# Rescheduled output tiles inside the attention loop and tail, earlier tanh issue, and an earlier PSUM release in the softmax normalisation

A Trainium2 kernel in raw Bass for eight cores, reviewed for correctness before it was run.

## The reference

~~~python
import numpy as np
import jax
import jax.numpy as jnp
def _softmax(x, axis=-1):
    return jax.nn.softmax(x, axis=axis)
def _gelu(x):
    return jax.nn.gelu(x, approximate=True)
def _silu(x):
    return jax.nn.silu(x)
def _sigmoid(x):
    return jax.nn.sigmoid(x)
def _layernorm(x, axis=-1, eps=1e-5):
    m = jnp.mean(x, axis=axis, keepdims=True)
    v = jnp.var(x, axis=axis, keepdims=True)
    return (x - m) / jnp.sqrt(v + eps)
def _scatter_add(tgt, idx, src, axis=0):
    return tgt.at[idx].add(src)
def _segment_sum(src, seg, n):
    return jax.ops.segment_sum(src, seg, n)
kernel_name = 'mk_recurrent_d1_jaxref_4096_8bd208'
def setup_inputs(seed: int = 0):
    np.random.seed(seed)
    _w = jnp.asarray
    def _L0_attn_setup():
        import jax, jax.numpy as jnp
        import numpy as np
        D_MODEL = 4096
        NUM_HEADS = 32
        HEAD_DIM = D_MODEL // NUM_HEADS
        Q_LAT = 12
        KV_LAT = 4
        B, S = (2, 2048)
        key = jax.random.key(seed)
        ks = jax.random.split(key, 6)
        sc = lambda fan_in: 1.0 / np.sqrt(fan_in)
        return {'x': jax.random.normal(ks[0], (B, S, D_MODEL), jnp.float32), 'Wq_d': jax.random.normal(ks[1], (D_MODEL, Q_LAT), jnp.float32) * sc(D_MODEL), 'bq_d': jnp.zeros((Q_LAT,), jnp.float32), 'W_qk': jax.random.normal(ks[2], (Q_LAT, NUM_HEADS * KV_LAT), jnp.float32) * sc(Q_LAT), 'b_qk': jnp.zeros((NUM_HEADS * KV_LAT,), jnp.float32), 'Wkv_d': jax.random.normal(ks[3], (D_MODEL, KV_LAT), jnp.float32) * sc(D_MODEL), 'bkv_d': jnp.zeros((KV_LAT,), jnp.float32), 'Wv_u': jax.random.normal(ks[4], (KV_LAT, NUM_HEADS * HEAD_DIM), jnp.float32) * sc(KV_LAT), 'bv_u': jnp.zeros((NUM_HEADS * HEAD_DIM,), jnp.float32), 'Wo': jax.random.normal(ks[5], (NUM_HEADS * HEAD_DIM, D_MODEL), jnp.float32) * sc(NUM_HEADS * HEAD_DIM), 'bo': jnp.zeros((D_MODEL,), jnp.float32)}
    _L0_attn_in = _L0_attn_setup()
    def _L0_ffn_setup():
        import jax, jax.numpy as jnp
        import numpy as np
        N_EXPERTS = 28
        TOP_K = 2
        RANK = 8
        LORA_ALPHA = 16
        SCALING = LORA_ALPHA / RANK
        TEMP = 1.0
        key = jax.random.key(seed)
        ks = jax.random.split(key, 5)
        B, S, D_IN, D_OUT = (4, 2048, 4096, 4096)
        x = jax.random.normal(ks[0], (B, S, D_IN), dtype=jnp.float32)
        base_W = jax.random.normal(ks[1], (D_OUT, D_IN), dtype=jnp.float32) * (1.0 / np.sqrt(D_IN))
        gate_W = jax.random.normal(ks[2], (N_EXPERTS, D_IN), dtype=jnp.float32) * (1.0 / np.sqrt(D_IN))
        lora_A = jax.random.normal(ks[3], (N_EXPERTS, RANK, D_IN), dtype=jnp.float32) * (1.0 / np.sqrt(D_IN))
        lora_B = jax.random.normal(ks[4], (N_EXPERTS, D_OUT, RANK), dtype=jnp.float32) * 0.01
        return {'x': x, 'base_W': base_W, 'gate_W': gate_W, 'lora_A': lora_A, 'lora_B': lora_B}
    _L0_ffn_in = _L0_ffn_setup()
    _d = {
        "L0_attn_x": _L0_attn_in["x"],
        "L0_attn_Wq_d": _L0_attn_in["Wq_d"],
        "L0_attn_bq_d": _L0_attn_in["bq_d"],
        "L0_attn_W_qk": _L0_attn_in["W_qk"],
        "L0_attn_b_qk": _L0_attn_in["b_qk"],
        "L0_attn_Wkv_d": _L0_attn_in["Wkv_d"],
        "L0_attn_bkv_d": _L0_attn_in["bkv_d"],
        "L0_attn_Wv_u": _L0_attn_in["Wv_u"],
        "L0_attn_bv_u": _L0_attn_in["bv_u"],
        "L0_attn_Wo": _L0_attn_in["Wo"],
        "L0_attn_bo": _L0_attn_in["bo"],
        "L0_ffn_base_W": _L0_ffn_in["base_W"],
        "L0_ffn_gate_W": _L0_ffn_in["gate_W"],
        "L0_ffn_lora_A": _L0_ffn_in["lora_A"],
        "L0_ffn_lora_B": _L0_ffn_in["lora_B"],
    }
    _x0 = _d["L0_attn_x"]
    _d["L0_attn_x"] = jax.random.normal(jax.random.fold_in(jax.random.key(seed), 1), (4, 2048, 4096), dtype=_x0.dtype)
    del _x0
    return _d
def reference(L0_attn_x, L0_attn_Wq_d, L0_attn_bq_d, L0_attn_W_qk, L0_attn_b_qk, L0_attn_Wkv_d, L0_attn_bkv_d, L0_attn_Wv_u, L0_attn_bv_u, L0_attn_Wo, L0_attn_bo, L0_ffn_base_W, L0_ffn_gate_W, L0_ffn_lora_A, L0_ffn_lora_B):
    def _L0_attn_ref(x, Wq_d, bq_d, W_qk, b_qk, Wkv_d, bkv_d, Wv_u, bv_u, Wo, bo):
        import jax, jax.numpy as jnp
        import numpy as np
        D_MODEL = 4096
        NUM_HEADS = 32
        HEAD_DIM = D_MODEL // NUM_HEADS
        Q_LAT = 12
        KV_LAT = 4
        B, S = (2, 2048)
        b, s, _ = x.shape
        C_q = x @ Wq_d + bq_d
        C_kv = x @ Wkv_d + bkv_d
        q = (C_q @ W_qk + b_qk).reshape(b, s, NUM_HEADS, KV_LAT)
        scores = jnp.einsum('bqhd,bkd->bhqk', q, C_kv) / jnp.sqrt(jnp.asarray(KV_LAT, x.dtype))
        attn = jax.nn.softmax(scores, axis=-1)
        V = (C_kv @ Wv_u + bv_u).reshape(b, s, NUM_HEADS, HEAD_DIM)
        out = jnp.einsum('bhqk,bkhd->bqhd', attn, V).reshape(b, s, NUM_HEADS * HEAD_DIM)
        return out @ Wo + bo
    def _L0_ffn_ref(x, base_W, gate_W, lora_A, lora_B):
        import jax, jax.numpy as jnp
        import numpy as np
        N_EXPERTS = 28
        TOP_K = 2
        RANK = 8
        LORA_ALPHA = 16
        SCALING = LORA_ALPHA / RANK
        TEMP = 1.0
        B, S, D_in = x.shape
        xf = x.reshape(B * S, D_in)
        base = xf @ base_W.T
        logits = xf @ gate_W.T
        top_vals, top_idx = jax.lax.top_k(logits, TOP_K)
        top_probs = jax.nn.softmax(top_vals / TEMP, axis=-1)
        N = xf.shape[0]
        gate_full = jnp.zeros((N, N_EXPERTS), dtype=xf.dtype).at[jnp.arange(N)[:, None], top_idx].add(top_probs)
        h = jnp.einsum('nd,erd->ner', xf, lora_A)
        h = h * (gate_full * SCALING)[:, :, None]
        lora_out = jnp.einsum('ner,eor->no', h, lora_B)
        out = base + lora_out
        return out.reshape(B, S, -1)
    x = L0_attn_x
    xn = _layernorm(x, axis=-1)
    s = _L0_attn_ref(xn, L0_attn_Wq_d, L0_attn_bq_d, L0_attn_W_qk, L0_attn_b_qk, L0_attn_Wkv_d, L0_attn_bkv_d, L0_attn_Wv_u, L0_attn_bv_u, L0_attn_Wo, L0_attn_bo)
    g = _silu(_L0_ffn_ref(xn, L0_ffn_base_W, L0_ffn_gate_W, L0_ffn_lora_A, L0_ffn_lora_B))
    x = x + s * g
    return x
~~~

## The kernel before

This version passed the check below.

Parts that the change does not touch are left out, as marked.

~~~python
import math
from contextlib import ExitStack
import numpy as np
import concourse.bass as bass
import concourse.mybir as mybir
from concourse.bass_utils import run_bass_kernel_spmd
F32 = mybir.dt.float32
BF16 = mybir.dt.bfloat16
F16 = mybir.dt.float16
AF = mybir.ActivationFunctionType
ALU = mybir.AluOpType
AX = mybir.AxisListType
FULL_CFG = dict(D=4096, T=1024, H=32, DH=128, QL=12, KL=4, E=28, R=8)
def build(cfg):
    D, T, H, DH = cfg["D"], cfg["T"], cfg["H"], cfg["DH"]
    QL, KL, E, R = cfg["QL"], cfg["KL"], cfg["E"], cfg["R"]
    KT = D // 128
    NT = T // 128
    ER = E * R
    N1 = 128
    N2 = ER - N1
    CH = 512
    EPS = 1e-5
    NLA = ER + E
    NKI = KT + 2
    XR, SQR = 12, 4
    PR = 5
    F1S = 26
    STEPS = 256
    UA, UT = 4, 52
    def step(u):
        return u // 128, (u // 64) % 2, (u // 16) % 4, u % 16
    ffn_at = [[] for _ in range(STEPS)]
    for g in range(STEPS // 16):
        for i, (s0, n) in enumerate(((0, 5), (5, 5), (10, 6))):
            lo = 0
            for k in range(n):
                hi = -(-NKI * (k + 1) // n)
                ffn_at[16 * g + s0 + k].append((UA + 3 * g + i, lo, hi))
                lo = hi
    unit_end = {blk[-1][0]: u for u, blk in enumerate(ffn_at)}
    extra_at = [[] for _ in range(STEPS)]
    ends = sorted(unit_end.values())
    extra_at[6].append(("k", 0, 0))
    m_step = ends[2:2 + KT]
    for m in range(KT):
        extra_at[m_step[m]].append(("m", m, 0))
    for ph in range(3):
        extra_at[64 * (ph + 1) + 3].append(("d", ph, 0))
    for n in range(13):
        at = max(133 + 7 * n, unit_end.get(4 * n + 2, 0) + 3)
        extra_at[min(u for u in ends if u >= at and u not in (193, 194, 195))].append(("f", n, 0))
    tail = [(UT + i, []) for i in range(2 * KT - UT)]
    tail[0][1].extend([("d", 3, 0), ("f", 0, 1)])
    for i, fs in ((1, ((1, 1), (2, 1))), (2, ((3, 1), (4, 1))), (3, ((5, 1), (6, 1))), (4, ((7, 1), (8, 1))),
                  (5, ((9, 1), (10, 1))), (6, ((11, 1), (12, 1))), (7, ((13, 0), (13, 1))), (8, ((14, 0),)),
                  (9, ((14, 1),)), (10, ((15, 0),)), (11, ((15, 1),))):
        tail[i][1].extend([("f", n, c) for n, c in fs])
    order = []
    for u in range(STEPS):
        order += [("s", u, 0), ("s", u, 1)] + extra_at[u]
    for _, ex in tail:
        order += ex
    pair = {e: i for i, e in enumerate(order)}
    finals = [e for e in order if e[0] == "f"]
    fin_no = {e: i for i, e in enumerate(finals)}
    NB = sum(e[0] == "f" for u in range(STEPS) for e in extra_at[u])
    def xbuf(i):
        return (i % 2, i // 2) if i < NB else (2 + (i - NB) % 5, (i - NB) // 5)
    nc = bass.Bass("TRN2", target_bir_lowering=False)
    dx = nc.dram_tensor("xT_own", [128, KT * T], F32, kind="ExternalInput")
    dxo = nc.dram_tensor("xT_oth", [128, KT * T], F32, kind="ExternalInput")
    dlatc = nc.dram_tensor("latc", [128, KT * 16], F32, kind="ExternalInput")
    dla = nc.dram_tensor("la", [128, KT * NLA], F32, kind="ExternalInput")
    dwqk = nc.dram_tensor("wqkz", [32, 8 * 128], F32, kind="ExternalInput")
    dwvu = nc.dram_tensor("wvuz", [128, H * 32], F32, kind="ExternalInput")
    dbias = nc.dram_tensor("biasv", [128, 1], F32, kind="ExternalInput")
    dbqk = nc.dram_tensor("bqkv", [128, 8], F32, kind="ExternalInput")
    dbo = nc.dram_tensor("bo", [128, KT], F32, kind="ExternalInput")
    dsel2 = nc.dram_tensor("sel2", [128, 128], F32, kind="ExternalInput")
    dsel8 = nc.dram_tensor("sel8", [32, 8], F32, kind="ExternalInput")
    did = nc.dram_tensor("idm", [128, 128], F32, kind="ExternalInput")
    dwo = nc.dram_tensor("wol", [KT, 128, 16 * 256], F32, kind="ExternalInput")
    dbw = nc.dram_tensor("bwl", [KT, 128, NKI * 128], F32, kind="ExternalInput")
    dout = nc.dram_tensor("outT", [KT, 128, T], F32, kind="ExternalOutput")
    es = ExitStack()
    with es:
        sbw = lambda st_, name, shape, dt: st_.enter_context(nc.sbuf_tensor(name, shape, dt))
        sbuf = lambda name, shape, dt: sbw(es, name, shape, dt)
        xb = sbuf("xb", [128, KT * T], BF16)
        bwr = sbuf("bwr", [128, 2 * NKI * 128], BF16)
        q1 = sbuf("q1", [128, 8 * CH], BF16)
        ckv4 = sbuf("ckv4", [128, 2 * T], BF16)
        kaug = sbuf("kaug", [128, 16 * 56], BF16)
        rstd = sbuf("rstd", [128, T], F32)
        hg1 = sbuf("hg1", [128, T], BF16)
        hg2 = sbuf("hg2", [128, T], BF16)
        wvuz = sbuf("wvuz_b", [128, H * 32], BF16)
        id_f = sbuf("id_f", [128, 128], F32)
# ... lines 100 to 109 left out
        boh = sbuf("boh", [128, KT], F32)
        f0a = sbuf("f0a", [128, 2 * CH], F16)
        f1a = sbuf("f1a", [128, 2 * CH], F16)
        es_q = ExitStack()
        q0 = sbw(es_q, "q0", [128, 8 * CH], BF16)
        es_q.close()
        es_xr = ExitStack()
        xr = [sbw(es_xr, "xr%d" % i, [128, 2 * CH], F32) for i in range(2)]
        es1 = ExitStack()
        latw = sbw(es1, "latw", [128, KT * 128], BF16)
# ... lines 120 to 135 left out
        mrow = sbw(es1, "mrow", [128, 6 * NT], F32)
        es1.close()
        es_tail = ExitStack()
        xr += [sbw(es_tail, "xr%d" % i, [128, 2 * CH], F32) for i in range(2, 6)]
        tbuf2 = sbw(es_tail, "tbuf2", [128, 2 * CH], F32)
        xr += [sbw(es_tail, "xr6", [128, 2 * CH], F32)]
        es_tail.close()
        es2 = ExitStack()
        wor = sbw(es2, "wor", [128, 2 * 16 * 256], BF16)
        pbuf = sbw(es2, "pbuf", [128, PR * 2 * CH], BF16)
        abuf = sbw(es2, "abuf", [128, 2 * T], BF16)
        f0b = sbw(es2, "f0b", [128, 14 * CH], F16)
        f1b = sbw(es2, "f1b", [128, (F1S - 2) * CH], F16)
        mbuf = sbw(es2, "mbuf", [128, 2 * D], BF16)
        tbuf = sbw(es2, "tbuf", [128, 2 * CH], F32)
        es2.close()
        es_xr.close()
        arena = es.enter_context(nc.psum_tensor("arena", [128, 8 * CH], F32))
        sem = lambda name: es.enter_context(nc.semaphore(name))
        d_small, d_latc, d_la, d_cst = sem("d_small"), sem("d_latc"), sem("d_la"), sem("d_cst")
        d_x = [sem("d_x%d" % i) for i in range(8)]
        d_xo = [sem("d_xo%d" % i) for i in range(XR)]
        d_bw = [sem("d_bw0"), sem("d_bw1")]
        d_wo = [sem("d_wo0"), sem("d_wo1")]
        d_xr = [sem("d_xr%d" % i) for i in range(7)]
        d_out = [sem("d_out%d" % i) for i in range(7)]
        p_cs, p_mean, p_st, p_lora, p_tr = sem("p_cs"), sem("p_mean"), sem("p_st"), sem("p_lora"), sem("p_tr")
        p_sto, p_q, p_gx, p_ka, p_ffn = sem("p_sto"), sem("p_q"), sem("p_gx"), sem("p_ka"), sem("p_ffn")
        p_sc, p_av, p_m, p_d, p_f = sem("p_sc"), sem("p_av"), sem("p_m"), sem("p_d"), sem("p_f")
        a_sq, a_sqo, a_mean, a_msq, a_ln = sem("a_sq"), sem("a_sqo"), sem("a_mean"), sem("a_msq"), sem("a_ln")
        a_rstd, a_h, a_gexp, a_q, a_exp = sem("a_rstd"), sem("a_h"), sem("a_gexp"), sem("a_q"), sem("a_exp")
        a_th = sem("a_th")
        v_one, v_latw, v_cst, v_lat, v_var = sem("v_one"), sem("v_latw"), sem("v_cst"), sem("v_lat"), sem("v_var")
        v_cen, v_ck, v_lg, v_top, v_gdel = sem("v_cen"), sem("v_ck"), sem("v_lg"), sem("v_top"), sem("v_gdel")
        v_gtx, v_hg, v_ka, v_f, v_cko = sem("v_gtx"), sem("v_hg"), sem("v_ka"), sem("v_f"), sem("v_cko")
        v_lato, v_m, v_nd, v_rec, v_a = sem("v_lato"), sem("v_m"), sem("v_nd"), sem("v_rec"), sem("v_a")
        v_w, v_u, v_o = sem("v_w"), sem("v_u"), sem("v_o")
        def bank(k, n=1):
            return arena[:, k * CH:(k + n) * CH]
        def tok(c):
            return slice(c * CH, (c + 1) * CH)
        def ktile(buf, kt, n):
            return buf[:, kt * n:(kt + 1) * n]
        def fslot(mo, c, n=1):
            s = mo % (F1S if c else 16)
            lo, hi = (f1a, f1b) if c else (f0a, f0b)
            return lo[:, s * CH:(s + n) * CH] if s < 2 else hi[:, (s - 2) * CH:(s - 2 + n) * CH]
        def pslot(u, half):
            e = (2 * u + half) % PR
            return pbuf[:, e * 2 * CH:(e + 1) * 2 * CH]
        def qslot(c, hf, i2):
            return (q1 if c else q0)[:, (hf * 4 + i2) * CH:(hf * 4 + i2 + 1) * CH]
        def mslot(m):
            return mbuf[:, (m % 2) * D + (m // 2) * 256:(m % 2) * D + (m // 2 + 1) * 256]
        def tb(i):
            return tbuf if i < NB or (i - NB) % 2 == 0 else tbuf2
        def tb_last(i):
            return None if i == 0 or i == NB + 1 else i - 1 if i <= NB else i - 2
        def x_load(g, kt):
            g.dma_start(out=ktile(xb, kt, T), in_=dx.ap()[:, kt * T:(kt + 1) * T]).then_inc(d_x[kt % 8], 16)
        def bw_load(g, mo):
            g.dma_start(out=ktile(bwr, mo % 2, NKI * 128), in_=dbw.ap()[mo]).then_inc(d_bw[mo % 2], 16)
        def wo_load(g, m):
            g.dma_start(out=ktile(wor, m % 2, 16 * 256), in_=dwo.ap()[m]).then_inc(d_wo[m % 2], 16)
        def prog_gpsimd(g):
            g.dma_start(out=latc[:, :], in_=dlatc.ap()).then_inc(d_latc, 16)
            for kt in range(KT):
                if kt >= 8:
                    g.wait_ge(d_x[kt % 8], 16 * (kt // 8))
                x_load(g, kt)
            for i in range(4):
                w = KT // 4 * NLA
                g.dma_start(out=la[:, i * w:(i + 1) * w], in_=dla.ap()[:, i * w:(i + 1) * w]).then_inc(d_la, 16)
# ... lines 209 to 225 left out
            wo_load(g, 1)
            used = [(-1, 0, 3)] + [(unit_end[2 * mo - 3], 0, mo) for mo in range(4, UT // 2)]
            used += [(m_step[m - 2], 1, m) for m in range(2, KT)]
            used += [(unit_end.get(2 * mo - 3, STEPS + mo), 0, mo) for mo in range(UT // 2, KT)]
            for _, what, n in sorted(used):
                if what == 0:
                    g.wait_ge(p_ffn, 2 * n - 2)
                    bw_load(g, n)
                else:
                    g.wait_ge(p_m, n - 1)
                    wo_load(g, n)
        def ffn_mm(t, unit, ki, k):
            mo, c = divmod(unit, 2)
            w = ktile(bwr, mo % 2, NKI * 128)[:, ki * 128:(ki + 1) * 128]
            if ki < KT:
                x = ktile(xb, ki, T)[:, tok(c)]
            elif ki == KT:
                x = hg1[:, tok(c)]
            else:
                w, x = w[0:N2], hg2[0:N2, tok(c)]
            return t.matmul(bank(k), w, x, start=(ki == 0), stop=(ki == NKI - 1), skip_group_check=True)
        def ffn_block(t, unit, lo, hi):
            mo = unit // 2
            if lo == 0:
                t.wait_ge(d_bw[mo % 2], 16 * (mo // 2 + 1))
                t.wait_ge(v_f, unit)
            for ki in range(lo, hi):
                mm = ffn_mm(t, unit, ki, 7)
            if hi == NKI:
                mm.then_inc(p_ffn, 1)
        def pair_free(t, e):
            i = pair[e]
            if i < 3:
                if i == 0:
                    t.wait_ge(a_q, 16)
                elif i == 1:
                    t.wait_ge(v_f, 3)
                else:
                    t.wait_ge(v_lato, 2)
                return
            kind, n, h = order[i - 3]
            if kind == "s":
                t.wait_ge(a_exp, 2 * n + h + 1)
            elif kind == "k":
                t.wait_ge(v_ka, 2)
            elif kind == "m":
                t.wait_ge(v_m, n + 1)
            elif kind == "d":
                t.wait_ge(v_rec, n + 1)
            else:
                t.wait_ge(v_u, 2 * fin_no[order[i - 3]] + 2)
        def pair_bank(e, b):
            return bank(2 * (pair[e] % 3) + b)
        def extra_mms(t, e):
            kind, n, c = e
            if kind == "k":
                t.wait_ge(v_cko, 4)
                pair_free(t, e)
                for kt in range(8):
                    mm = t.matmul(pair_bank(e, 0)[:, kt * 8:(kt + 1) * 8], ckv4[0:32, T + kt * 128:T + (kt + 1) * 128],
                                  sel8[:, :], start=True, stop=True, skip_group_check=True)
                mm.then_inc(p_ka, 1)
            elif kind == "m":
                t.wait_ge(d_wo[n % 2], 16 * (n // 2 + 1))
                if n == 0:
                    t.wait_ge(d_cst, 16 * 4)
                pair_free(t, e)
                for i2 in range(4):
                    for j in range(4):
                        h = (n % 2) * 16 + i2 * 4 + j
                        mm = t.matmul(pair_bank(e, 0)[32 * j:32 * j + 32, 0:256], wvuz[:, h * 32:(h + 1) * 32],
                                      ktile(wor, n % 2, 16 * 256)[:, (i2 * 4 + j) * 256:(i2 * 4 + j + 1) * 256],
                                      start=(i2 == 0), stop=(i2 == 3), skip_group_check=True)
                mm.then_inc(p_m, 1)
            elif kind == "d":
                t.wait_ge(v_nd, n + 1)
                pair_free(t, e)
                t.matmul(pair_bank(e, 0), sel2[:, :], tbuf[:, 0:CH], start=True, stop=True,
                         skip_group_check=True).then_inc(p_d, 1)
            else:
                t.wait_ge(v_a, 2 * c + 2)
                t.wait_ge(v_m, 2 * n + 2)
                pair_free(t, e)
                for b in range(2):
                    for hf in range(2):
                        mm = t.matmul(pair_bank(e, b), mbuf[:, hf * D + (2 * n + b) * 128:hf * D + (2 * n + b + 1) * 128],
                                      abuf[:, hf * T + c * CH:hf * T + (c + 1) * CH],
                                      start=(hf == 0), stop=(hf == 1), skip_group_check=True)
                mm.then_inc(p_f, 1)
# ... lines 315 to 327 left out
        def av(t, u):
# ... lines 329 to 332 left out
            if u == 8:
                t.wait_ge(v_ka, 2)
            if first and u > 0:
                t.wait_ge(v_nd, u // 64)
            t.wait_ge(a_exp, 2 * u + 2)
            for j in range(4):
                mm = t.matmul(bank(6)[32 * j:32 * j + 32, :], kaug[:, kt * 56 + 24 - 8 * i2:kt * 56 + 56 - 8 * i2],
                              pslot(u, j // 2)[:, (j % 2) * CH:(j % 2 + 1) * CH],
                              start=first, stop=last, skip_group_check=True)
            mm.then_inc(p_av, 1)
        def prog_tensor(t):
# ... lines 344 to 382 left out
            units_late = [(un, ki, k) for un, k in ((0, 7), (1, 2), (2, 3)) for ki in (KT, KT + 1)]
            units_late += [(3, ki, 7) for ki in range(NKI)]
            t.wait_ge(a_h, 1)
            done = 0
            for o in range(KT):
                if o < 18:
                    upto = -(-len(units) * (o + 1) // 18)
                    for un, ki, k in units[done:upto]:
                        if un == 2 and ki == 0:
                            t.wait_ge(d_bw[1], 16)
                        ffn_mm(t, un, ki, k)
                    done = upto
                else:
                    if o == 18:
                        t.wait_ge(v_hg, 4)
                        done = 0
                    upto = -(-len(units_late) * (o - 17) // 18)
                    for un, ki, k in units_late[done:upto]:
                        if un == 3 and ki == 0:
                            t.wait_ge(v_f, 1)
                        mm = ffn_mm(t, un, ki, k)
                        if ki == NKI - 1:
                            mm.then_inc(p_ffn, 1)
                    done = upto
                if o == 1:
# ... lines 408 to 411 left out
                    mm.then_inc(p_tr, 1)
                if o >= 2 and (o - 2) % 3 == 0 and o < 26:
                    n = (o - 2) // 3
                    if n == 0:
# ... lines 416 to 418 left out
                        t.wait_ge(v_lg, 1)
                    else:
                        t.wait_ge(a_q, 2 * n)
                    for c in range(2):
# ... lines 423 to 425 left out
                if o in (9, 11, 13, 15):
                    n = (o - 9) // 2
                    blk, c = divmod(n, 2)
                    if n == 0:
                        t.wait_ge(v_gtx, 1)
                    else:
                        t.wait_ge(v_hg, n)
                    w = (N1, N2)[blk]
                    for i in range(4):
                        tt = 4 * c + i
                        mm = t.matmul(bank(6)[0:w, i * 128:(i + 1) * 128],
                                      gtx[:, tt * ER + blk * N1:tt * ER + blk * N1 + w], id_b[:, :],
                                      start=True, stop=True, skip_group_check=True)
                    mm.then_inc(p_gx, 1)
                if o == 19:
                    for kt in range(8):
                        mm = t.matmul(bank(6)[:, kt * 8:(kt + 1) * 8], ckv4[0:32, kt * 128:(kt + 1) * 128], sel8[:, :],
                                      start=True, stop=True, skip_group_check=True)
                    mm.then_inc(p_ka, 1)
                if o == 0:
                    t.wait_ge(v_lat, 1)
                t.wait_ge(d_xo[o % XR], 16 * (o // XR + 1))
                t.wait_ge(a_sqo, o + 1)
                for c in range(2):
                    xo = ktile(xst, o % XR, T)[:, tok(c)]
                    s0, s1 = o == 0, o == KT - 1
                    t.matmul(bank(4 + c)[0:32, :], onesd[:, 0:32], xo, start=s0, stop=s1, skip_group_check=True)
                    t.matmul(bank(4 + c)[32:64, :], onesd[:, 0:32], ktile(xsq, o % SQR, T)[:, tok(c)], start=s0, stop=s1,
                             skip_group_check=True)
                    mm = t.matmul(bank(4 + c)[64:96, :], ktile(latw, o, 128)[:, 0:32], xo, start=s0, stop=s1,
                                  skip_group_check=True)
                mm.then_inc(p_sto, 1)
            for un, ki, k in units_late[done:]:
                mm = ffn_mm(t, un, ki, k)
            mm.then_inc(p_ffn, 1)
            for u in range(STEPS):
                for unit, lo, hi in ffn_at[u]:
                    ffn_block(t, unit, lo, hi)
                scores(t, u)
                if u >= 2:
                    av(t, u - 2)
                for e in extra_at[u]:
                    extra_mms(t, e)
            ffn_block(t, UT, 0, 10)
            av(t, STEPS - 2)
            ffn_block(t, UT, 10, 20)
            av(t, STEPS - 1)
            for unit, extras in tail:
                ffn_block(t, unit, 20 if unit == UT else 0, NKI)
                for e in extras:
                    extra_mms(t, e)
        def prog_scalar(s):
            for kt in range(KT):
                s.wait_ge(d_x[kt % 8], 16 * (kt // 8 + 1))
                if kt >= SQR:
                    s.wait_ge(p_st, kt - SQR + 1)
                s.activation(ktile(xsq, kt % SQR, T), ktile(xb, kt, T), AF.Square).then_inc(a_sq, 1)
            s.wait_ge(p_mean, 1)
            s.activation(mean_f[:, :], bank(0, 2), AF.Identity).then_inc(a_mean, 1)
            s.wait_ge(a_mean, 1)
            s.activation(var_f[:, :], mean_f[:, :], AF.Square).then_inc(a_msq, 1)
            s.wait_ge(v_var, 1)
            s.activation(var_f[:, :], var_f[:, :], AF.Ln).then_inc(a_ln, 1)
            s.wait_ge(a_ln, 1)
            s.activation(rstd[:, :], var_f[:, :], AF.Exp, scale=-0.5).then_inc(a_rstd, 1)
            def square_oth(o):
                s.wait_ge(d_xo[o % XR], 16 * (o // XR + 1))
                if o < SQR:
                    s.wait_ge(p_st, KT)
                else:
                    s.wait_ge(p_sto, o - SQR + 1)
                s.activation(ktile(xsq, o % SQR, T), ktile(xst, o % XR, T), AF.Square).then_inc(a_sqo, 1)
            for o in range(SQR):
                square_oth(o)
            s.wait_ge(p_lora, 1)
            s.activation(h1_f[:, :], bank(2, 2), AF.Identity).then_inc(a_h, 1)
            s.activation(h2_f[0:N2, :], bank(0, 2)[0:N2], AF.Identity).then_inc(a_h, 1)
            for o in range(SQR, KT):
                if o - SQR == 5:
                    s.wait_ge(v_gdel, 1)
                    s.activation(mrow[:, 5 * NT:6 * NT], mrow[:, 4 * NT:5 * NT], AF.Exp, scale=-1.0).then_inc(a_gexp, 1)
                if o - SQR >= 2 and (o - SQR - 2) % 3 == 0 and o - SQR < 26:
                    n = (o - SQR - 2) // 3
                    s.wait_ge(p_q, n + 1)
                    s.wait_ge(v_cst, 2)
                    for c in range(2):
                        s.activation(qslot(c, n // 4, n % 4), bank(c), AF.Identity, bias=bqkh[:, n:n + 1],
                                     scale=0.5).then_inc(a_q, 1)
                square_oth(o)
            s.wait_ge(p_sto, KT)
            s.wait_ge(p_tr, 1)
            s.activation(lat_f[0:32, :], bank(4, 2)[0:32], AF.Identity).then_inc(a_mean, 1)
            s.wait_ge(a_mean, 2)
            s.activation(var_f[0:32, :], lat_f[0:32, :], AF.Square).then_inc(a_msq, 1)
            s.wait_ge(v_var, 2)
            s.activation(var_f[0:32, :], var_f[0:32, :], AF.Ln).then_inc(a_ln, 1)
            s.wait_ge(a_ln, 2)
            s.activation(var_f[0:32, :], var_f[0:32, :], AF.Exp, scale=-0.5).then_inc(a_rstd, 1)
            def tanh(e):
                i = fin_no[e]
                _, n, c = e
                s.wait_ge(v_f, 2 * (2 * n + 1) + c + 1)
                if tb_last(i) is not None:
                    s.wait_ge(v_o, tb_last(i) + 1)
                s.activation(tb(i)[:, :], fslot(2 * n, c, 2), AF.Tanh, scale=0.5).then_inc(a_th, 1)
            s.wait_ge(p_lora, 1)
            for u in range(STEPS):
                for e in extra_at[u]:
                    if e[0] == "f":
                        if fin_no[e] == 0:
                            s.wait_ge(v_a, 2)
                        elif u >= 193:
                            s.wait_ge(v_a, 3)
                        tanh(e)
                for half in range(2):
                    k = 2 * u + half
                    s.wait_ge(p_sc, k + 1)
                    if k >= PR:
                        s.wait_ge(p_av, (k - PR) // 2 + 1)
                    p = 2 * (pair[("s", u, half)] % 3)
                    s.activation(pslot(u, half), bank(p, 2), AF.Exp).then_inc(a_exp, 1)
            s.wait_ge(v_a, 4)
            for _, extras in tail:
                for e in extras:
                    if e[0] == "f":
                        tanh(e)
        def centre(v, kt):
            v.tensor_tensor(ktile(xb, kt, T), ktile(xb, kt, T), mean_f[:, :], ALU.subtract).then_inc(v_cen, 1)
        def ffn_out(v, unit, k=7):
            mo, c = divmod(unit, 2)
            v.wait_ge(p_ffn, unit + 1)
            v.tensor_tensor(fslot(mo, c), bank(k), rstd[:, tok(c)], ALU.mult).then_inc(v_f, 1)
        def keys_rows(v, n, src):
            kg = kaug.ap().rearrange("p (g c) -> p g c", g=16)
            v.wait_ge(p_ka, n + 1)
            v.tensor_copy(kg[:, 8 * n:8 * n + 8, 24:32], src[:, 0:64].rearrange("p (g c) -> p g c", g=8)).then_inc(v_ka, 1)
        def av_out(v, ph):
            v.wait_ge(p_av, 64 * (ph + 1))
            if ph >= 2:
                v.wait_ge(v_o, NB if ph == 3 else sum(e[0] == "f" for u in range(193) for e in extra_at[u]))
            v.tensor_copy(tbuf[:, 0:CH], bank(6)).then_inc(v_nd, 1)
        def extra_out(v, e):
            kind, n, c = e
            src = bank(2 * (pair[e] % 3))
            if kind == "k":
                keys_rows(v, 1, src)
            elif kind == "m":
                v.wait_ge(p_m, n + 1)
                v.tensor_scalar(mslot(n), src[:, 0:256], 0.5, None, ALU.mult).then_inc(v_m, 1)
            elif kind == "d":
                v.wait_ge(p_d, n + 1)
                v.reciprocal(tbuf[:, CH:2 * CH], src).then_inc(v_rec, 1)
                v.wait_ge(v_rec, n + 1)
                c_, hf = divmod(n, 2)
                v.tensor_tensor(abuf[:, hf * T + c_ * CH:hf * T + (c_ + 1) * CH], tbuf[:, 0:CH], tbuf[:, CH:2 * CH],
                                ALU.mult).then_inc(v_a, 1)
            else:
                i = fin_no[e]
                w = tb(i)
                v.wait_ge(a_th, i + 1)
                v.scalar_tensor_tensor(w[:, :], w[:, :], 1.0, fslot(2 * n, c, 2), ALU.add, ALU.mult).then_inc(v_w, 1)
                v.wait_ge(p_f, i + 1)
                v.wait_ge(v_w, i + 1)
                for b in range(2):
                    wb = w[:, b * CH:(b + 1) * CH]
                    v.scalar_tensor_tensor(wb, bank(2 * (pair[e] % 3) + b), boh[:, 2 * n + b:2 * n + b + 1], wb,
                                           ALU.add, ALU.mult).then_inc(v_u, 1)
                v.wait_ge(v_u, 2 * i + 2)
                k, used = xbuf(i)
                v.wait_ge(d_xr[k], 16 * (used + 1))
                v.tensor_tensor(xr[k][:, :], w[:, :], xr[k][:, :], ALU.add).then_inc(v_o, 1)
        def prog_vector(v):
            v.memset(onesd[:, :], 1.0 / D).then_inc(v_one, 1)
            v.memset(ones8[:, :], 1.0).then_inc(v_one, 1)
            v.memset(latw[:, :], 0.0).then_inc(v_latw, 1)
            v.wait_ge(v_latw, 1)
            v.wait_ge(d_latc, 16)
            lw = latw.ap().rearrange("p (g c) -> p g c", g=KT)
            lc = latc.ap().rearrange("p (g c) -> p g c", g=KT)
            for j in range(4):
                v.tensor_copy(lw[:, :, 32 * j:32 * j + KL], lc[:, :, 0:KL]).then_inc(v_latw, 1)
            v.tensor_copy(lw[:, :, 8:8 + QL], lc[:, :, KL:16]).then_inc(v_latw, 1)
            v.memset(kaug[:, :], 0.0).then_inc(v_cst, 1)
            v.wait_ge(d_small, 16 * 5)
            v.tensor_scalar(bqkh[:, :], bqk[:, :], 0.5, None, ALU.mult).then_inc(v_cst, 1)
            v.tensor_scalar(boh[:, :], bo_f[:, :], 0.5, None, ALU.mult).then_inc(v_cst, 1)
            v.wait_ge(p_cs, 1)
            v.tensor_scalar(ncs[:, :], bank(6)[:, 0:1], -1.0, None, ALU.mult).then_inc(v_cst, 1)
# ... lines 614 to 649 left out
            v.wait_ge(v_top, 7)
            v.reciprocal(row(2), row(4)).then_inc(v_top, 1)
            v.wait_ge(v_top, 8)
            v.tensor_scalar(row(3), row(2), -2.0, 2.0, ALU.mult, ALU.add).then_inc(v_top, 1)
# ... lines 654 to 659 left out
            v.tensor_copy(gtx.ap().rearrange("p (a r) -> p a r", r=R),
                          gtk.ap().unsqueeze(2).to_broadcast([128, NT * E, R])).then_inc(v_gtx, 1)
            v.wait_ge(a_h, 2)
            for n in range(4):
                blk, c = divmod(n, 2)
                hg, hf, w = ((hg1, h1_f, N1), (hg2, h2_f, N2))[blk]
                v.wait_ge(p_gx, n + 1)
                v.tensor_tensor(hg[0:w, tok(c)], bank(6)[0:w], hf[0:w, tok(c)], ALU.mult).then_inc(v_hg, 1)
            ffn_out(v, 0, 7)
            keys_rows(v, 0, bank(6))
            ffn_out(v, 1, 2)
            ffn_out(v, 2, 3)
            v.wait_ge(p_sto, KT)
            v.wait_ge(a_msq, 2)
            v.scalar_tensor_tensor(var_f[0:32, :], bank(4, 2)[32:64], EPS, var_f[0:32, :], ALU.add,
                                   ALU.subtract).then_inc(v_var, 1)
            v.scalar_tensor_tensor(h1_f[0:32, :], lat_f[0:32, :], ncs[0:32, 0:1], bank(4, 2)[64:96], ALU.mult,
                                   ALU.add).then_inc(v_lato, 2)
            v.wait_ge(a_rstd, 2)
            v.wait_ge(v_lato, 2)
            v.tensor_tensor(h1_f[0:32, :], h1_f[0:32, :], var_f[0:32, :], ALU.mult).then_inc(v_lato, 1)
            v.wait_ge(v_lato, 3)
            v.tensor_scalar(ckv4[0:32, T:2 * T], h1_f[0:32, :], biasv[0:32, 0:1], None, ALU.add).then_inc(v_cko, 1)
            for j in range(1, 4):
                v.tensor_scalar(ckv4[32 * j:32 * j + 6, T:2 * T], h1_f[0:6, :], biasv[0:6, 0:1], None,
                                ALU.add).then_inc(v_cko, 1)
            ffn_out(v, 3, 7)
            for u in range(STEPS):
                for unit, lo, hi in ffn_at[u]:
                    if hi == NKI:
                        ffn_out(v, unit)
                if u >= 2 and (u - 2) % 64 == 63:
                    av_out(v, (u - 2) // 64)
                for e in extra_at[u]:
                    extra_out(v, e)
            av_out(v, 3)
            for unit, extras in tail:
                ffn_out(v, unit)
                for e in extras:
                    extra_out(v, e)
        def prog_sync(sy):
            for src, dst in ((did, id_f), (dsel2, sel2), (dbias, biasv), (dbqk, bqk), (dbo, bo_f)):
                sy.dma_start(out=dst[:, :], in_=src.ap()).then_inc(d_small, 16)
            def out_tiles(dram, e):
                _, n, c = e
                return dram.rearrange("m p t -> p m t")[:, 2 * n:2 * n + 2, tok(c)]
            def pair3(i):
                return xr[xbuf(i)[0]].ap().rearrange("p (m t) -> p m t", m=2)
            def res_load(i):
                _, n, c = finals[i]
                k, used = xbuf(i)
                if used > 0:
                    sy.wait_ge(d_out[k], 16 * used)
                sy.dma_start(out=pair3(i), in_=dx.ap().rearrange("p (m t) -> p m t", m=KT)[:, 2 * n:2 * n + 2, tok(c)]
                             ).then_inc(d_xr[k], 16)
            def out_store(i):
                sy.wait_ge(v_o, i + 1)
                sy.dma_start(out=out_tiles(dout.ap(), finals[i]), in_=pair3(i)).then_inc(d_out[xbuf(i)[0]], 16)
            sy.wait_ge(p_sc, STEPS)
            res_load(0)
            res_load(1)
            for i in range(NB):
                out_store(i)
                if i + 2 < NB:
                    res_load(i + 2)
            sy.wait_ge(p_m, KT)
            for i in range(NB, NB + 4):
                res_load(i)
            sy.wait_ge(p_av, STEPS)
            res_load(NB + 4)
            for i in range(NB, len(finals)):
                out_store(i)
                if i >= NB + 2 and i + 3 < len(finals):
                    res_load(i + 3)
            for k in range(7):
                sy.wait_ge(d_out[k], 16 * (1 + max(xbuf(i)[1] for i in range(len(finals)) if xbuf(i)[0] == k)))
        with nc.Block() as block:
            block.gpsimd(prog_gpsimd)
# ... lines 738 to 742 left out
def _host_layouts(cfg, inputs):
    D, T, H, DH = cfg["D"], cfg["T"], cfg["H"], cfg["DH"]
    QL, KL, E, R = cfg["QL"], cfg["KL"], cfg["E"], cfg["R"]
    KT = D // 128
    ER = E * R
    f32 = np.float32
    C = lambda a: np.ascontiguousarray(a, dtype=f32)
# ... lines 750 to 791 left out
def kernel(**inputs):
    cfg = FULL_CFG
    D, T = cfg["D"], cfg["T"]
    KT = D // 128
    x = np.asarray(inputs["L0_attn_x"], dtype=np.float32)
    B, S, _ = x.shape
# ... lines 798 to 802 left out
    for c in range(n_cores):
# ... lines 804 to 806 left out
        m["xT_oth"] = feat(x[b, (1 - q) * T:(2 - q) * T, :])
        in_maps.append(m)
    res = run_bass_kernel_spmd(nc, in_maps, core_ids=list(range(n_cores)))
    out = np.empty((B, S, D), dtype=np.float32)
# ... lines 811 to 815 left out
~~~

## The change

The thirteen final output tiles computed during the attention steps move to fixed quiet steps, away from the steps where an FFN unit or an M product ends. ScalarE issues each tile's tanh one step ahead, so VectorE finds it ready. In the tail, FFN unit 53 is split so that its first twenty matmuls run while VectorE normalises the last phase, and the second-half tiles shift to follow. The denominator is copied from PSUM to SBUF before its reciprocal, and a new semaphore `v_dc` releases the bank pair after the copy.

~~~diff
--- before.py
+++ after.py
@@ -46,22 +46,22 @@
     for m in range(KT):
         extra_at[m_step[m]].append(("m", m, 0))
     for ph in range(3):
         extra_at[64 * (ph + 1) + 3].append(("d", ph, 0))
+    f_step = [u for u in range(136, STEPS) if u % 16 in (7, 12) and not 193 <= u <= 199][:12] + [252]
     for n in range(13):
-        at = max(133 + 7 * n, unit_end.get(4 * n + 2, 0) + 3)
-        extra_at[min(u for u in ends if u >= at and u not in (193, 194, 195))].append(("f", n, 0))
-    tail = [(UT + i, []) for i in range(2 * KT - UT)]
-    tail[0][1].extend([("d", 3, 0), ("f", 0, 1)])
-    for i, fs in ((1, ((1, 1), (2, 1))), (2, ((3, 1), (4, 1))), (3, ((5, 1), (6, 1))), (4, ((7, 1), (8, 1))),
-                  (5, ((9, 1), (10, 1))), (6, ((11, 1), (12, 1))), (7, ((13, 0), (13, 1))), (8, ((14, 0),)),
+        extra_at[f_step[n]].append(("f", n, 0))
+        assert f_step[n] > max(unit_end.get(4 * n + 2, 0), m_step[2 * n + 1]) + 1
+    tail = [(UT, 20, NKI, [("d", 3, 0)]), (UT + 1, 0, 20, [("f", 0, 1)])]
+    for i, fs in ((1, ((1, 1),)), (2, ((2, 1), (3, 1))), (3, ((4, 1), (5, 1))), (4, ((6, 1), (7, 1))),
+                  (5, ((8, 1), (9, 1))), (6, ((10, 1), (11, 1))), (7, ((12, 1), (13, 0))), (8, ((13, 1), (14, 0))),
                   (9, ((14, 1),)), (10, ((15, 0),)), (11, ((15, 1),))):
-        tail[i][1].extend([("f", n, c) for n, c in fs])
+        tail.append((UT + i, 20 if i == 1 else 0, NKI, [("f", n, c) for n, c in fs]))
     order = []
     for u in range(STEPS):
         order += [("s", u, 0), ("s", u, 1)] + extra_at[u]
-    for _, ex in tail:
-        order += ex
+    for blk in tail:
+        order += blk[3]
     pair = {e: i for i, e in enumerate(order)}
     finals = [e for e in order if e[0] == "f"]
     fin_no = {e: i for i, e in enumerate(finals)}
     NB = sum(e[0] == "f" for u in range(STEPS) for e in extra_at[u])
@@ -168,9 +168,9 @@
         v_one, v_latw, v_cst, v_lat, v_var = sem("v_one"), sem("v_latw"), sem("v_cst"), sem("v_lat"), sem("v_var")
         v_cen, v_ck, v_lg, v_top, v_gdel = sem("v_cen"), sem("v_ck"), sem("v_lg"), sem("v_top"), sem("v_gdel")
         v_gtx, v_hg, v_ka, v_f, v_cko = sem("v_gtx"), sem("v_hg"), sem("v_ka"), sem("v_f"), sem("v_cko")
         v_lato, v_m, v_nd, v_rec, v_a = sem("v_lato"), sem("v_m"), sem("v_nd"), sem("v_rec"), sem("v_a")
-        v_w, v_u, v_o = sem("v_w"), sem("v_u"), sem("v_o")
+        v_w, v_u, v_o, v_dc = sem("v_w"), sem("v_u"), sem("v_o"), sem("v_dc")
         def bank(k, n=1):
             return arena[:, k * CH:(k + n) * CH]
         def tok(c):
             return slice(c * CH, (c + 1) * CH)
@@ -270,9 +270,9 @@
                 t.wait_ge(v_ka, 2)
             elif kind == "m":
                 t.wait_ge(v_m, n + 1)
             elif kind == "d":
-                t.wait_ge(v_rec, n + 1)
+                t.wait_ge(v_dc, n + 1)
             else:
                 t.wait_ge(v_u, 2 * fin_no[order[i - 3]] + 2)
         def pair_bank(e, b):
             return bank(2 * (pair[e] % 3) + b)
@@ -469,10 +469,10 @@
             ffn_block(t, UT, 0, 10)
             av(t, STEPS - 2)
             ffn_block(t, UT, 10, 20)
             av(t, STEPS - 1)
-            for unit, extras in tail:
-                ffn_block(t, unit, 20 if unit == UT else 0, NKI)
+            for unit, lo, hi, extras in tail:
+                ffn_block(t, unit, lo, hi)
                 for e in extras:
                     extra_mms(t, e)
         def prog_scalar(s):
             for kt in range(KT):
@@ -529,24 +529,24 @@
                     s.wait_ge(v_o, tb_last(i) + 1)
                 s.activation(tb(i)[:, :], fslot(2 * n, c, 2), AF.Tanh, scale=0.5).then_inc(a_th, 1)
             s.wait_ge(p_lora, 1)
             for u in range(STEPS):
-                for e in extra_at[u]:
-                    if e[0] == "f":
-                        if fin_no[e] == 0:
-                            s.wait_ge(v_a, 2)
-                        elif u >= 193:
-                            s.wait_ge(v_a, 3)
-                        tanh(e)
+                if u + 1 in f_step:
+                    n = f_step.index(u + 1)
+                    if n == 0:
+                        s.wait_ge(v_a, 2)
+                    elif u >= 193:
+                        s.wait_ge(v_a, 3)
+                    tanh(("f", n, 0))
                 for half in range(2):
                     k = 2 * u + half
                     s.wait_ge(p_sc, k + 1)
                     if k >= PR:
                         s.wait_ge(p_av, (k - PR) // 2 + 1)
                     p = 2 * (pair[("s", u, half)] % 3)
                     s.activation(pslot(u, half), bank(p, 2), AF.Exp).then_inc(a_exp, 1)
             s.wait_ge(v_a, 4)
-            for _, extras in tail:
+            for _, _, _, extras in tail:
                 for e in extras:
                     if e[0] == "f":
                         tanh(e)
         def centre(v, kt):
@@ -573,9 +573,11 @@
                 v.wait_ge(p_m, n + 1)
                 v.tensor_scalar(mslot(n), src[:, 0:256], 0.5, None, ALU.mult).then_inc(v_m, 1)
             elif kind == "d":
                 v.wait_ge(p_d, n + 1)
-                v.reciprocal(tbuf[:, CH:2 * CH], src).then_inc(v_rec, 1)
+                v.tensor_copy(tbuf[:, CH:2 * CH], src).then_inc(v_dc, 1)
+                v.wait_ge(v_dc, n + 1)
+                v.reciprocal(tbuf[:, CH:2 * CH], tbuf[:, CH:2 * CH]).then_inc(v_rec, 1)
                 v.wait_ge(v_rec, n + 1)
                 c_, hf = divmod(n, 2)
                 v.tensor_tensor(abuf[:, hf * T + c_ * CH:hf * T + (c_ + 1) * CH], tbuf[:, 0:CH], tbuf[:, CH:2 * CH],
                                 ALU.mult).then_inc(v_a, 1)
@@ -692,10 +694,11 @@
                     av_out(v, (u - 2) // 64)
                 for e in extra_at[u]:
                     extra_out(v, e)
             av_out(v, 3)
-            for unit, extras in tail:
-                ffn_out(v, unit)
+            for unit, _, hi, extras in tail:
+                if hi == NKI:
+                    ffn_out(v, unit)
                 for e in extras:
                     extra_out(v, e)
         def prog_sync(sy):
             for src, dst in ((did, id_f), (dsel2, sel2), (dbias, biasv), (dbqk, bqk), (dbo, bo_f)):
~~~

## The check

The check is the build for the chip, then a run in the instruction-level simulator with its race detector on. The run must end, and the outputs must be finite and agree with the reference within bounds. The ways it can end:

A. it passes
B. a data race: two accesses to the same memory (SBUF, PSUM or DRAM) that nothing orders, a PSUM bank conflict among them
C. a semaphore race: a wait that different increments can meet, or an increment or clear that is not ordered with a wait and can change what the wait sees
D. deadlock or hang: instructions wait on each other for ever, whether the build finds the cycle, the simulator stops, or the run times out
E. NaN or inf turns up in an output or on the way
F. wrong values: finite, but they differ from the reference by more than the check allows
G. a read of memory that was never written or still holds another tile's data, or an access out of bounds
H. the build refuses the kernel: no space, an operand or instruction that the hardware rules do not allow, or a check of the builder such as low-precision accumulation
I. the chip stops the program with an error

## The review, before the run

**Schedule.** `f_step` evaluates to 140, 151, 156, 167, 172, 183, 188, 204, 215, 220, 231, 236, 252. That is thirteen distinct steps, so `NB` stays 13. The tightest assert is n=12: unit 50 ends at 249 and 252 > 250. No f step shares a step with an m (residues 4, 9, 15), a d (67, 131, 195) or the k. The tail lists (0..12,1), (13,0), (13,1), (14,0), (14,1), (15,0), (15,1) once each, in the old order. `fin_no`, `xbuf` and the `d_out` totals therefore still agree.

**tbuf, the place that deserves the least trust.** It serves the tanh tiles and the d normalisation.
- Tile 0's tanh now runs at u=139 behind `s.wait_ge(v_a, 2)`, and d1 is at step 131.
- `av_out(2)` at step 193 waits for `v_o` to reach the count of f steps below 193, which is 7. Those are 140 through 188.
- The next tanh is for step 204, issued at u=203. The test `u >= 193` holds there, so it waits `v_a` 3.
- The last in-loop tanh is issued at u=251, and `av_out(3)` waits `v_o` 13. The first tail tanh waits `v_a` 4 and `v_o` 13.
- Every other in-loop tanh waits `v_o >= i`, so the previous tile has left `tbuf`.

**Deadlock from the earlier tanh.** At u = f_step−1 ScalarE stops before exp(u). It needs `v_f` 4n+3, from a unit ending at or before f_step−2. It also needs `v_o` i, from a tile at least five steps before f_step. TensorE reaches both with exps already issued. VectorE's `a_th` wait needs nothing later than exp(f_step−2). No cycle.

**Bank pairs.** `pair` is rebuilt from `order`, and TensorE issues in the same order. The f at 252 is released to s(254,0) by `v_u` 26. In the tail, d3 waits on s(254,1), f(0,1) on s(255,0), f(1,1) on s(255,1), f(2,1) on d3 through `v_dc` 4, and f(3,1) on f(0,1) through `v_u` 28. All of these arrive earlier in the VectorE program.

**v_dc.** There is one increment per d, on VectorE only. The copy is the only reader of that pair, so releasing on it is sound. `v.wait_ge(v_dc, n + 1)` orders the copy before the in-place reciprocal, and the existing `v_rec` wait orders the multiply. The copy writes `tbuf[:, CH:2*CH]`, while TensorE's d matmul reads only the first half.

**Split unit 53.** The (0,20) block waits `d_bw` and `v_f` 53, and VectorE runs `ffn_out(52)` before d3. Only `hi == NKI` increments `p_ffn`, and VectorE skips `ffn_out` on the partial block. Bank 7 is untouched between the halves, and `start` is set only at ki=0.

**fslot reuse, c=0, sixteen slots.** Slot 0 is rewritten by unit 32 at 153, after tile 0 at 140. Slot 1 is rewritten by unit 34 at 164. Slot 2 is rewritten at 175 after 151, slot 4 at 196 after 156, slot 6 at 217 after 167, and slot 8 at 239 after 172. Slot 10 is rewritten in the tail after 183.

**fslot reuse, c=1.** Unit 53 rewrites slot 0 and follows f(0,1) on VectorE. Unit 57 rewrites slot 2 after f(1,1). Tail inputs are ready: f(13,0) needs unit 54 and follows unit 59; f(15,0) follows unit 62.

**Aliased tail buffers.** `tbuf2` and `xr6` overlay `pbuf`, still behind `v_a` 4 and `p_av` 256. `xr2` to `xr5` overlay `wor`, behind `p_m` 32. `xr0` and `xr1` overlay `q0`, behind `p_sc` 256.

**Numerics and build.** The copy is fp32 to fp32, so values are unchanged. One more semaphore makes about 92, below the 256 on the core, of which some are reserved. SBUF allocation does not change.

Chances: A 93%, B 2%, C 0.5%, D 2%, E 0.5%, F 1%, G 0.5%, H 0.5%, I 0%.

Forecast: A

## The result

The version passed the check. It also gave the right result on a Trainium2 chip.

## An earlier try

An earlier version of this change deadlocked:

~~~text
DeadlockException: Deadlock detected!
simulate(): machine quiescent with 5 timeline(s) still parked — deadlock:
  core 0 I-280: parked on SemWait { wait: SyncWait { sync_type: semaphore, id: 151, ant_name: Some("p_ffn"), wait_mode: sem_ge_imm, wait_value: Some(52), wait_reg: None }, receive_overhead_ns: 8 }
  core 0 I-6283: parked on SemWait { wait: SyncWait { sync_type: semaphore, id: 166, ant_name: Some("a_exp"), wait_mode: sem_ge_imm, wait_value: Some(493), wait_reg: None }, receive_overhead_ns: 12 }
  core 0 I-8771: parked on SemWait { wait: SyncWait { sync_type: semaphore, id: 181, ant_name: Some("v_f"), wait_mode: sem_ge_imm, wait_value: Some(51), wait_reg: None }, receive_overhead_ns: 4 }
  core 0 I-9303: parked on SemWait { wait: SyncWait { sync_type: semaphore, id: 167, ant_name: Some("a_th"), wait_mode: sem_ge_imm, wait_value: Some(13), wait_reg: None }, receive_overhead_ns: 11 }
  core 0 I-9576: parked on SemWait { wait: SyncWait { sync_type: semaphore, id: 190, ant_name: Some("v_o"), wait_mode: sem_ge_imm, wait_value: Some(13), wait_reg: None }, receive_overhead_ns: 0 }
  Core 0: DVE waits for ACT, ACT waits for DVE.
[cut]
~~~

From that version to this one:

~~~diff
--- before.py
+++ after.py
@@ -41,33 +41,32 @@
     unit_end = {blk[-1][0]: u for u, blk in enumerate(ffn_at)}
     extra_at = [[] for _ in range(STEPS)]
     ends = sorted(unit_end.values())
     extra_at[6].append(("k", 0, 0))
     m_step = ends[2:2 + KT]
     for m in range(KT):
         extra_at[m_step[m]].append(("m", m, 0))
     for ph in range(3):
         extra_at[64 * (ph + 1) + 3].append(("d", ph, 0))
-    f_step = [u for u in range(136, STEPS) if u % 16 in (7, 12) and not 193 <= u <= 199][:13]
+    f_step = [u for u in range(136, STEPS) if u % 16 in (7, 12) and not 193 <= u <= 199][:12] + [252]
     for n in range(13):
         extra_at[f_step[n]].append(("f", n, 0))
-        assert n == 12 or f_step[n] > max(unit_end.get(4 * n + 2, 0), m_step[2 * n + 1]) + 1
-    tail = [(UT + i, []) for i in range(2 * KT - UT)]
-    tail[0][1].append(("d", 3, 0))
-    for i, fs in ((1, ((0, 1), (1, 1))), (2, ((2, 1), (3, 1))), (3, ((4, 1), (5, 1))), (4, ((6, 1), (7, 1))),
+        assert f_step[n] > max(unit_end.get(4 * n + 2, 0), m_step[2 * n + 1]) + 1
+    tail = [(UT, 20, NKI, [("d", 3, 0)]), (UT + 1, 0, 20, [("f", 0, 1)])]
+    for i, fs in ((1, ((1, 1),)), (2, ((2, 1), (3, 1))), (3, ((4, 1), (5, 1))), (4, ((6, 1), (7, 1))),
                   (5, ((8, 1), (9, 1))), (6, ((10, 1), (11, 1))), (7, ((12, 1), (13, 0))), (8, ((13, 1), (14, 0))),
                   (9, ((14, 1),)), (10, ((15, 0),)), (11, ((15, 1),))):
-        tail[i][1].extend([("f", n, c) for n, c in fs])
+        tail.append((UT + i, 20 if i == 1 else 0, NKI, [("f", n, c) for n, c in fs]))
     order = []
     for u in range(STEPS):
         order += [("s", u, 0), ("s", u, 1)] + extra_at[u]
-    for _, ex in tail:
-        order += ex
+    for blk in tail:
+        order += blk[3]
     pair = {e: i for i, e in enumerate(order)}
     finals = [e for e in order if e[0] == "f"]
     fin_no = {e: i for i, e in enumerate(finals)}
     NB = sum(e[0] == "f" for u in range(STEPS) for e in extra_at[u])
     def xbuf(i):
         return (i % 2, i // 2) if i < NB else (2 + (i - NB) % 5, (i - NB) // 5)
     nc = bass.Bass("TRN2", target_bir_lowering=False)
     dx = nc.dram_tensor("xT_own", [128, KT * T], F32, kind="ExternalInput")
     dxo = nc.dram_tensor("xT_oth", [128, KT * T], F32, kind="ExternalInput")
@@ -465,20 +464,20 @@
                 scores(t, u)
                 if u >= 2:
                     av(t, u - 2)
                 for e in extra_at[u]:
                     extra_mms(t, e)
             ffn_block(t, UT, 0, 10)
             av(t, STEPS - 2)
             ffn_block(t, UT, 10, 20)
             av(t, STEPS - 1)
-            for unit, extras in tail:
-                ffn_block(t, unit, 20 if unit == UT else 0, NKI)
+            for unit, lo, hi, extras in tail:
+                ffn_block(t, unit, lo, hi)
                 for e in extras:
                     extra_mms(t, e)
         def prog_scalar(s):
             for kt in range(KT):
                 s.wait_ge(d_x[kt % 8], 16 * (kt // 8 + 1))
                 if kt >= SQR:
                     s.wait_ge(p_st, kt - SQR + 1)
                 s.activation(ktile(xsq, kt % SQR, T), ktile(xb, kt, T), AF.Square).then_inc(a_sq, 1)
             s.wait_ge(p_mean, 1)
@@ -540,19 +539,19 @@
                     tanh(("f", n, 0))
                 for half in range(2):
                     k = 2 * u + half
                     s.wait_ge(p_sc, k + 1)
                     if k >= PR:
                         s.wait_ge(p_av, (k - PR) // 2 + 1)
                     p = 2 * (pair[("s", u, half)] % 3)
                     s.activation(pslot(u, half), bank(p, 2), AF.Exp).then_inc(a_exp, 1)
             s.wait_ge(v_a, 4)
-            for _, extras in tail:
+            for _, _, _, extras in tail:
                 for e in extras:
                     if e[0] == "f":
                         tanh(e)
         def centre(v, kt):
             v.tensor_tensor(ktile(xb, kt, T), ktile(xb, kt, T), mean_f[:, :], ALU.subtract).then_inc(v_cen, 1)
         def ffn_out(v, unit, k=7):
             mo, c = divmod(unit, 2)
             v.wait_ge(p_ffn, unit + 1)
             v.tensor_tensor(fslot(mo, c), bank(k), rstd[:, tok(c)], ALU.mult).then_inc(v_f, 1)
@@ -690,20 +689,21 @@
             for u in range(STEPS):
                 for unit, lo, hi in ffn_at[u]:
                     if hi == NKI:
                         ffn_out(v, unit)
                 if u >= 2 and (u - 2) % 64 == 63:
                     av_out(v, (u - 2) // 64)
                 for e in extra_at[u]:
                     extra_out(v, e)
             av_out(v, 3)
-            for unit, extras in tail:
-                ffn_out(v, unit)
+            for unit, _, hi, extras in tail:
+                if hi == NKI:
+                    ffn_out(v, unit)
                 for e in extras:
                     extra_out(v, e)
         def prog_sync(sy):
             for src, dst in ((did, id_f), (dsel2, sel2), (dbias, biasv), (dbqk, bqk), (dbo, bo_f)):
                 sy.dma_start(out=dst[:, :], in_=src.ap()).then_inc(d_small, 16)
             def out_tiles(dram, e):
                 _, n, c = e
                 return dram.rearrange("m p t -> p m t")[:, 2 * n:2 * n + 2, tok(c)]
             def pair3(i):
~~~

## Which parts matter

Each of these was run through the same check:

- the change without its part at lines 473 to 539 (from `for unit, extras in tail:`) of the kernel before: was refused by the build ("ValueError: too many values to unpack (expected 2) /   line 804, in kernel: nc = build(cfg) /   line 741, in build: block.tensor(prog_tensor)")
- the change without its part at lines 577 to 697 (from `v.reciprocal(tbuf[:, CH:2 * CH], src).then_inc(v_rec, 1)`) of the kernel before: was refused by the build ("ValueError: too many values to unpack (expected 2) /   line 801, in kernel: nc = build(cfg) /   line 740, in build: block.vector(prog_vector)")

## Why

**Tile steps and the early tanh.** The earlier try decides this place.
- It took the first thirteen entries of the step list, so tile 12 sat at step 247. Its assert carried the exemption `n == 12 or`.
- Tile 12's tanh waits for `v_f` 51, which `ffn_out` of unit 50 raises. Unit 50 is i=1 of g=15, so it ends at step 249.
- In VectorE's code, the tile's `v.wait_ge(a_th, i + 1)` with value 13 comes at step 247, before the `ffn_out` of step 249.
- In ScalarE's code, the tanh comes at u=246, before that step's two exps.
- So VectorE stood at `a_th` 13 with the `v_f` 51 increment still ahead of it, and ScalarE stood at `v_f` 51 with the `a_th` 13 increment still ahead of it. The tool says "DVE waits for ACT, ACT waits for DVE".
- TensorE's wait for `a_exp` 493 is the first exp of step 246 (2·246+1), which lies behind the blocked tanh. The `p_ffn` 52 and `v_o` 13 waits follow from the same stop.

In this version tile 12 is at 252 and the assert covers every n. `f_step[n] > max(unit_end.get(4 * n + 2, 0), m_step[2 * n + 1]) + 1` puts the unit's end at least two steps before the tile. Here 252 > 250, so `ffn_out` of unit 50 comes before the tile's `a_th` wait in VectorE's code.

**Unit 53 and slot 0.** Unit 53 is mo=26, c=1. With `F1S = 26` its output goes to slot 0, which tile (0,1) still has to read. The list now runs `(UT + 1, 0, 20, [("f", 0, 1)])` first, and `if hi == NKI:` holds `ffn_out` of unit 53 back to the second block. VectorE's `v.wait_ge(v_w, i + 1)` closes the tile's last read of the slot before that write. The earlier try put (0,1) after the whole of unit 53, where `ffn_out` would have replaced slot 0 before VectorE's read of it. Its deadlock came sooner, so that fault is read from the code and not run.

**The denominator.** `tensor_copy` is now the only reader of the d pair, so `t.wait_ge(v_dc, n + 1)` may free it. If `reciprocal` still read `src`, the next matmul into the pair could race it (not run). `v.wait_ge(v_dc, n + 1)` orders the copy before the in-place reciprocal. The Trainium skill's VectorE page says that the drain after an operation does not make a same-engine read after write safe, and names a semaphore among the remedies.

**tbuf.** Tile 0's tanh at u=139 waits `v_a` 2. `av_out(2)` at step 193 waits for the seven tiles before it. The tanh at u=203 waits `v_a` 3. `av_out(3)` waits for `NB`, which is 13. The tail's first tanh waits `v_a` 4 and `v_o` 13.

**What the runs settle.** Both runs with a part left out stopped at "too many values to unpack (expected 2)". They show that the TensorE and VectorE loops over `tail` must change together with its four-field entries. The ScalarE loop `for _, _, _, extras in tail:` lies in neither left-out part, so that it must change too is read from the code. They say nothing of `v_dc` or of the early tanh by themselves. The step from the earlier try changes both the step list and the tail, and no run separates the two. The cycle itself is pinned by its parked waits. No timing is shown, so any gain in speed is open.

## On a chip

The result line reports that this version also gave the right result on a Trainium2 chip, so that much is not open here. A simulator pass alone would leave real engine timing open: the Trainium skill's PSUM page describes colliding accesses to one bank and quadrant that return wrong data, and this kernel guards against them with its own semaphore waits. Nothing shown gives the number of chip runs or their duration.

## The review in hindsight

The forecast was right. The deciding step was "The tightest assert is n=12: unit 50 ends at 249 and 252 > 250", together with the argument that the unit ScalarE's early stop needs ends at or before `f_step`−2. That is the margin the earlier try lacked at step 247. The line "Unit 53 rewrites slot 0 and follows f(0,1) on VectorE" closed the second place where the earlier order was unsound.

There is one real slip, without effect on the outcome. On the tail's bank pairs the review says "All of these arrive earlier in the VectorE program". The releases by s(254,1), s(255,0) and s(255,1) are `a_exp` increments, and ScalarE makes them. They are safe because those exps stand before `s.wait_ge(v_a, 4)` in ScalarE's code. `v_a` 4 itself depends on the d tile, which needs the first of them.

## What to carry to other kernels

When an instruction is issued earlier on one engine, find the increment it waits for and check that the engine making it reaches that point before it waits for the moved instruction in turn. An assert that states this margin should hold for every index: in the earlier try the one exempted tile was the one that deadlocked. When tiles move past the producers of a slot ring, work out the slot of each later write and confirm that it follows the last read. Runs that stop at an unpacking error in the build say nothing about the synchronisation behind it.
